# A change to a kernel

A Trainium2 kernel in raw Bass. Each change is traced through the code before it is run; then its result is given, and at the end why.

## The inputs

From the reference program:

~~~python
kernel_name = 'mk_decoder_preln_d2_seqx_r8_9af73f'
~~~

The reference program's inputs, by name, type and shape:

~~~text
x: float32 [64, 64, 128]
ctx_768: float32 [64, 64, 96]
L0_attn_W_in: float32 [512, 128]
L0_attn_conv_w: float32 [256, 1, 4]
L0_attn_conv_b: float32 [256]
L0_attn_W_x: float32 [40, 256]
L0_attn_W_dt: float32 [256, 8]
L0_attn_b_dt: float32 [256]
L0_attn_A_log: float32 [256, 16]
L0_attn_D: float32 [256]
L0_attn_W_out: float32 [128, 256]
L0_xattn_Wq: float32 [128, 128]
L0_xattn_bq: float32 [128]
L0_xattn_Wk: float32 [96, 128]
L0_xattn_bk: float32 [128]
L0_xattn_Wv: float32 [96, 128]
L0_xattn_bv: float32 [128]
L0_xattn_Wo: float32 [128, 128]
L0_xattn_bo: float32 [128]
L0_ffn_Wg: float32 [128, 8]
L0_ffn_W1: float32 [8, 128, 512]
L0_ffn_b1: float32 [8, 512]
L0_ffn_W2: float32 [8, 512, 128]
L0_ffn_b2: float32 [8, 128]
L1_attn_in_proj_weight: float32 [384, 128]
L1_attn_in_proj_bias: float32 [384]
L1_attn_out_proj_weight: float32 [128, 128]
L1_attn_out_proj_bias: float32 [128]
L1_xattn_Wq: float32 [128, 128]
L1_xattn_bq: float32 [128]
L1_xattn_Wk: float32 [96, 128]
L1_xattn_bk: float32 [128]
L1_xattn_Wv: float32 [96, 128]
L1_xattn_bv: float32 [128]
L1_xattn_Wo: float32 [128, 128]
L1_xattn_bo: float32 [128]
L1_ffn_router_w: float32 [8, 128]
L1_ffn_gate_w: float32 [8, 128, 256]
L1_ffn_gate_b: float32 [8, 256]
L1_ffn_up_w: float32 [8, 128, 256]
L1_ffn_up_b: float32 [8, 256]
L1_ffn_down_w: float32 [8, 256, 128]
L1_ffn_down_b: float32 [8, 128]
~~~

## The kernel

This version passes the check below. Parts that the changes do not touch are left out, as marked.

~~~python
import numpy as np
from contextlib import ExitStack
import concourse.bass as bass
from concourse import mybir
BATCH, SEQ, D, DC = 64, 64, 128, 96
TOKENS = BATCH * SEQ
P = 128
GROUP = 512
TILES = GROUP // P
GROUPS = TOKENS // GROUP
EXPERTS = 8
HEADS, HD = 16, 8
LN_EPS = 1e-5
# ... lines 14 to 19 left out
class Count:
    def __init__(self, sem, base=0):
        self.sem, self.base, self.n = sem, base, 0
    def at(self, n):
# ... lines 24 to 28 left out
def linker(eng, count):
    def link(ins):
        count(ins)
        eng.wait_ge(count.sem, count.at(count.n))
        return ins
    return link
def bc(ap, axis, n):
    ap = ap.unsqueeze(axis)
    shape = list(ap.shape)
    shape[axis] = n
# ... lines 39 to 41 left out
class Memory:
    def __init__(self, nc, ctx, prefix):
        self.nc, self.ctx, self.prefix = nc, ctx, prefix
        self.sems = []
    def sb(self, name, shape, dt=F32):
        return self.ctx.enter_context(self.nc.sbuf_tensor(f"{self.prefix}_{name}", shape, dt))
    def ps(self, name, shape):
        return self.ctx.enter_context(self.nc.psum_tensor(f"{self.prefix}_{name}", shape, F32))
    def sem(self, name):
        self.sems.append(self.nc.alloc_semaphore(name=f"{self.prefix}_{name}"))
        return self.sems[-1]
    def clear(self):
        self.nc.clear_and_free_semaphores(self.sems)
        self.nc.all_engine_barrier()
class LayerNorm:
    LINKS = 3
    def __init__(self, m, tiles=TILES):
        self.stats = m.sb("stats", [P, tiles, 6])
        self.sum = m.sb("ln_sum", [P, tiles])
        self.mean = m.sb("ln_mean", [P, tiles])
        self.diff = m.sb("ln_diff", [P, tiles])
        self.m2 = m.sb("ln_m2", [P, tiles])
        self.dm2 = m.sb("ln_dm2", [P, tiles])
        self.var_eps = m.sb("ln_var_eps", [P, tiles])
        self.rstd = m.sb("ln_rstd", [P, tiles])
        self.minus_half = m.sb("ln_minus_half", [P, tiles])
def layer_norm_stats(v, link, x, ln):
    for t in range(TILES):
        ins = v.bn_stats(ln.stats[:, t, :], x[:, t, :])
    link(ins)
    layer_norm_moments(v, link, ln)
def layer_norm_moments(v, link, ln):
    v.tensor_tensor(ln.sum[:, :], ln.stats[:, :, 1], ln.stats[:, :, 4], ALU.add)
    v.tensor_tensor(ln.diff[:, :], ln.stats[:, :, 1], ln.stats[:, :, 4], ALU.subtract)
    link(v.tensor_tensor(ln.m2[:, :], ln.stats[:, :, 2], ln.stats[:, :, 5], ALU.add))
# ... lines 77 to 82 stand in the diff
                              ALU.subtract, ALU.mult)
    return ins
def reach(eng, sem, value):
    if not (isinstance(value, int) and value <= 0):
        eng.wait_ge(sem, value)
def everything(t):
# ... lines 89 to 95 stand in the diff
    EXP_AND_LN = "natural_log_exp_and_others"
    PAD = TAPS - 1
    SEQS = GROUP // SEQ
# ... lines 99 to 103 left out
    HALF = GROUP // 2
    with ExitStack() as ctx:
        m = Memory(nc, ctx, pre)
        ctx.callback(m.clear)
        ident = m.sb("ident", [P, P])
# ... lines 109 to 117 left out
        ln = LayerNorm(m, LANES)
# ... lines 119 to 139 left out
        rows_bc = nc.dram_tensor(f"{pre}_rows_bc", (2, 2 * N, GROUP), F32).ap()
        pA = m.ps("pA", [P, DECAYS, SEQS, SEQ])
        pT = m.ps("pT", [P, 2, 2, 2 * P])
        pY = m.ps("pY", [P, 2, HALF])
        pM = m.ps("pM", [P, 2, GROUP])
# ... lines 145 to 150 stand in the diff
        xd_psum, low_ready, c_psum, c_ready = m.sem("xd_psum"), m.sem("low_ready"), m.sem("c_psum"), m.sem("c_ready")
        bc_ready, bc_out = m.sem("bc_ready"), m.sem("bc_out")
        b_in = [m.sem(f"b_in{i}") for i in range(CHUNKS)]
# ... lines 154 to 159 left out
        y_ready, o_psum, o_done = m.sem("y_ready"), m.sem("o_psum"), m.sem("o_done")
        block = ctx.enter_context(nc.Block())
        NW = 7
        def xg(g):
            return x[:, g * TILES:(g + 1) * TILES, :]
        def lanes(part):
            return slice((0, TILES, 2 * TILES)[part], (TILES, 2 * TILES, LANES)[part])
        def bank(name, g):
            first = {"xT": pM[:, 0, :], "x0": pM[:, 1, :], "x1": pT[:, 0, :, :].rearrange("p a b -> p (a b)"),
# ... lines 169 to 173 left out
            if g == 0 and name in first:
                return first[name]
# ... lines 176 to 179 left out
        def _(sp):
            def load(g, n, sem):
                sp.dma_start(x[:, g * TILES:(g + n) * TILES, :],
                             src.rearrange("(n p) d -> p n d", p=P)[:, g * TILES:(g + n) * TILES, :]
                             ).then_inc(sem, 16)
            load(0, 1, x_first)
            sp.dma_start(conv_w, w[pre + "_conv_w"].rearrange("a b c -> (a b c)").partition_broadcast(P)
                         ).then_inc(taps_in, 16)
            sp.dma_start(everything(w_in_t), w[f"{pre}_w_in_t"]).then_inc(taps_in, 16)
            sp.dma_start(everything(ident), w["ident"]).then_inc(ident_in, 16)
            for buf, name in ((conv_b, "conv_b"), (a_neg, "a_log"), (w_x, "w_x"), (w_dt, "w_dt"), (b_dt, "b_dt"),
                              (d_skip, "d_skip"), (w_out_t, "w_out_t")):
                sp.dma_start(everything(buf), w[f"{pre}_{name}"]).then_inc(w_in, 16)
            load(1, GROUPS - 1, x_rest)
# ... lines 194 to 197 left out
            def load_b(g, i):
                reach(sp, dbx_ready, (g - 1) * N + (i + 1) * PER)
                sp.dma_start(b_sb[:, i * PER:(i + 1) * PER, :],
                             rows_bc[g % 2, i * PER:(i + 1) * PER, :].partition_broadcast(P)).then_inc(b_in[i], 16)
            sp.wait_ge(x_first, 16)
            sp.wait_ge(x_rest, 16)
            for g in range(GROUPS):
# ... lines 205 to 210 stand in the diff
            pool.memset(xnT[:, :, 0:PAD], 0.0).then_inc(consts, 1)
            pool.memset(zeros[:, :], 0.0).then_inc(consts, 1)
            pool.wait_ge(consts, 3)
            def rstd(part):
                at = lanes(part)
                pool.wait_ge(var_ready, part + 1)
                pool.tensor_tensor(ln.rstd[:, at], ln.var_eps[:, at], ln.minus_half[:, at],
                                   ALU.pow).then_inc(rstd_ready, 1)
            def normalised(g):
                pool.wait_ge(rstd_ready, 3)
                pool.wait_ge(xT_psum, g)
                for t in range(TILES):
                    n = g * TILES + t
                    ins = pool.tensor_scalar(xn[:, t, :], xg(g)[:, t, :], ln.mean[:, n:n + 1], ln.rstd[:, n:n + 1],
                                             ALU.subtract, ALU.mult)
                ins.then_inc(xn_ready, 1)
            def soft_fix(g):
                pool.wait_ge(ln_ready, g + 1)
                pool.wait_ge(err_ready, g + 1)
                pool.tensor_tensor(lnv[:, :, :], lnv[:, :, :], e1[:, :, :], ALU.subtract).then_inc(fix_ready, 1)
# ... lines 231 to 249 left out
            rstd(0)
            rstd(1)
            rstd(2)
            pool.wait_ge(b_in[0], 16)
            pool.wait_ge(dbx_ready, 1)
            for k in range(K):
# ... lines 256 to 261 left out
                    gate(c - 1)
                if n == 13 and c + 1 < GROUPS:
                    soft_fix(c + 1)
# ... lines 265 to 270 stand in the diff
            v.wait_ge(consts, 3)
            v.wait_ge(x_first, 16)
            link = linker(v, Count(chain, 0))
            def layer_norm(part):
                if part == 1:
                    v.wait_ge(x_rest, 16)
                at = lanes(part)
                for n in range(at.start, at.stop):
                    ins = v.bn_stats(ln.stats[:, n, :], x[:, n, :])
                link(ins)
                mean_a, mean_b = ln.stats[:, at, 1], ln.stats[:, at, 4]
                v.tensor_tensor(ln.sum[:, at], mean_a, mean_b, ALU.add)
                v.tensor_tensor(ln.diff[:, at], mean_a, mean_b, ALU.subtract)
                link(v.tensor_tensor(ln.m2[:, at], ln.stats[:, at, 2], ln.stats[:, at, 5], ALU.add))
                v.tensor_scalar(ln.mean[:, at], ln.sum[:, at], 0.5, None, ALU.mult)
                v.tensor_scalar(ln.m2[:, at], ln.m2[:, at], 1.0 / D, LN_EPS, ALU.mult, ALU.add)
                link(v.scalar_tensor_tensor(ln.dm2[:, at], ln.diff[:, at], 0.25, ln.diff[:, at], ALU.mult, ALU.mult))
                v.tensor_tensor(ln.var_eps[:, at], ln.m2[:, at], ln.dm2[:, at], ALU.add).then_inc(var_ready, 1)
# ... lines 289 to 295 left out
            def first_products():
                v.wait_ge(ln_ready, 1)
                v.wait_ge(err_ready, 1)
                v.tensor_tensor(lnv[:, :, :], lnv[:, :, :], e1[:, :, :], ALU.subtract).then_inc(fix_ready, 1)
# ... lines 300 to 306 left out
            def normalised(g):
                reach(v, xT_psum, g)
                v.wait_ge(rstd_ready, g + 1)
# ... lines 310 to 315 left out
            def rounding_of_1p(g):
                v.wait_ge(soft_link, 2 * g + 2)
                v.scalar_tensor_tensor(e1[:, :, :], e1p[:, :, :], -1.0, e1[:, :, :], ALU.add,
                                       ALU.subtract).then_inc(err_ready, 1)
# ... lines 320 to 363 left out
            def residual(g):
                v.wait_ge(o_psum, g + 1)
                v.tensor_tensor(xg(g), bank("out", g).rearrange("p (t d) -> p t d", d=D), xg(g),
                                ALU.add).then_inc(o_done, 1)
# ... lines 368 to 373 left out
            v.tensor_scalar(a_neg[:, :, :], a_neg[:, :, :], -1.0, None, ALU.mult).then_inc(setup, 1)
# ... lines 375 to 377 left out
            v.wait_ge(w_in, 16 * NW)
# ... lines 379 to 387 left out
            for k in range(K + 1):
# ... lines 389 to 400 left out
                if c + 1 < GROUPS:
                    if n == 8:
                        rounding_of_1p(c + 1)
                    if n == 12:
# ... lines 405 to 410 stand in the diff
            act.preload_act_table_set(EXP_AND_LN)
            act.wait_ge(consts, 3)
# ... lines 413 to 481 left out
            act.wait_ge(w_in, 16 * NW)
# ... lines 483 to 493 left out
            for k in range(K + 2):
                c, n = k // N, k % N
                if k < K:
                    if n == 0:
                        act.wait_ge(dt_ready, c + 1)
                    if k == 0:
                        act.wait_ge(setup, 1)
# ... lines 501 to 530 left out
        def _(pe):
# ... lines 532 to 633 left out
            def project_out(g, tiles):
                if tiles[0] == 0:
                    pe.wait_ge(y_ready, g + 1)
                    pe.wait_ge(z_ready, 2 * min(g + 3, GROUPS))
                    if g + 2 >= GROUPS:
                        pe.wait_ge(o_done, g)
# ... lines 640 to 649 left out
            pe.wait_ge(w_in, 16 * NW)
# ... lines 651 to 713 left out
def sparse_ffn_phase(nc, pre, w, src, dst, gated):
# ... lines 715 to 721 left out
    LANES = GROUPS * TILES
    slots = nc.dram_tensor(f"{pre}_slots", (E * CAP + BLOCK, ROW), F32).ap()
    answers = nc.dram_tensor(f"{pre}_answers", (2 * TOKENS, D), F32).ap()
    with ExitStack() as ctx:
        m = Memory(nc, ctx, pre)
        ctx.callback(m.clear)
        ident = m.sb("ident", [P, P])
# ... lines 729 to 737 left out
        stats = m.sb("stats", [P, LANES, 6])
        ln_sum, mean, diff, m2, dm2, var_eps, rstd, minus_half = (
# ... lines 740 to 748 left out
        both = m.sb("both", [P, 2, TILES, E], BF16)
# ... lines 750 to 752 left out
        at = m.sb("at", [P, 2, TILES, E])
# ... lines 754 to 763 left out
        before = m.sb("before", [1, BLOCKS])
# ... lines 765 to 776 left out
        bank = m.ps("bank", [P, 8, GROUP])
        T0, L0, R0 = 0, 2, 4
        H0, Y0, X0 = 0, 4, 6
        consts_in, x_first, x_rest = m.sem("consts_in"), m.sem("x_first"), m.sem("x_rest")
        consts, bf_ready, ids_done = m.sem("consts"), m.sem("bf_ready"), m.sem("ids_done")
        var_ready, rstd_ready, xn_ready = m.sem("var_ready"), m.sem("rstd_ready"), m.sem("xn_ready")
# ... lines 783 to 798 left out
        NW = 7
# ... lines 800 to 802 left out
        def _(sp):
            def load(g, n, sem):
                sp.dma_start(x[:, g * TILES:(g + n) * TILES, :],
                             src.rearrange("(n p) d -> p n d", p=P)[:, g * TILES:(g + n) * TILES, :]
                             ).then_inc(sem, 16)
            load(0, 1, x_first)
            for buf, name in ((ident, "ident"), (wr, pre + "_wr"), (rev, "rev"), (tri, "tri"), (region, "region"),
                              (ids, "ids"), (plan, "plan")):
                sp.dma_start(everything(buf), w[name]).then_inc(consts_in, 16)
# ... lines 812 to 849 left out
        def _(pool):
            pool.memset(minus_half[:, :], -0.5).then_inc(consts, 1)
            pool.memset(pad[:, :, 0:D], 0.0).then_inc(consts, 1)
            pool.memset(pad[:, :, D:ROW].bitcast(I32), 2 * TOKENS).then_inc(consts, 1)
# ... lines 854 to 857 left out
            for part, (lo, hi) in enumerate(((0, TILES), (TILES, LANES))):
                pool.wait_ge(var_ready, part + 1)
                pool.tensor_tensor(rstd[:, lo:hi], var_eps[:, lo:hi], minus_half[:, lo:hi],
                                   ALU.pow).then_inc(rstd_ready, 1)
            pool.wait_ge(consts_in, 16 * NW)
# ... lines 863 to 883 left out
        def _(v):
            link = linker(v, Count(chain, 0))
            def layer_norm(lo, hi):
# ... lines 887 to 895 left out
                v.tensor_tensor(var_eps[:, lo:hi], m2[:, lo:hi], dm2[:, lo:hi], ALU.add).then_inc(var_ready, 1)
            def normal(g):
                v.wait_ge(rstd_ready, 1 if g == 0 else 2)
# ... lines 899 to 937 left out
            v.wait_ge(consts_in, 16 * NW)
# ... lines 939 to 1013 left out
        def _(act):
# ... lines 1015 to 1025 left out
            def copy_bT(j):
                act.wait_ge(bT_psum, j + 1)
                reach(act, h_psum, 2 * (j - 1))
                act.activation(xT[:, j % 2, :], bank[:, X0 + j % 2, 0:BLOCK], ACT.Identity).then_inc(bT_ready, 1)
# ... lines 1030 to 1048 left out
        def _(pe):
            pe.wait_ge(consts_in, 16 * NW)
# ... lines 1051 to 1126 left out
class Stage:
# ... lines 1128 to 1131 left out
COLS = HD + 1
HALF = P // 2
LANES = GROUPS * TILES
O_END = 2 * HEADS * COLS
# ... lines 1136 to 1163 stand in the diff
    kT = m.sb("kT", [P, 2, 4, GROUP])
    vd = m.sb("vd", [P, 2, 2 * TILES, HEADS // 2, 2, COLS])
    smax = m.sb("smax", [P, 4, 8])
# ... lines 1167 to 1172 left out
    if guarded:
        nan_sum = m.sb("nan_sum", [P, GROUP])
        nan_col = m.sb("nan_col", [P, 4])
# ... lines 1176 to 1182 stand in the diff
        alt_dram = nc.dram_tensor(f"{pre}_alt_all", (BATCH, D), F32).ap()
        st.alt = alt
        lim_done, s_neg, nan_added, k_sum = m.sem("lim_done"), m.sem("s_neg"), m.sem("nan_added"), m.sem("k_sum")
# ... lines 1186 to 1189 left out
    pS, pPT, pO, pM = bank[:, 0:4, :], bank[:, 4, :], bank[:, 5, :], bank[:, 6:8, :]
    w_in = m.sem("w_in")
    kv_first, kv_rest = m.sem("kv_first"), m.sem("kv_rest")
    consts, setup, bias_psum, bias_ready = m.sem("consts"), m.sem("setup"), m.sem("bias_psum"), m.sem("bias_ready")
    var_ready, rstd_ready, xn_ready = m.sem("var_ready"), m.sem("rstd_ready"), m.sem("xn_ready")
    xT_psum, xnT_ready = m.sem("xT_psum"), m.sem("xnT_ready")
    k_psum, k_ready, q_psum, q_ready = m.sem("k_psum"), m.sem("k_ready"), m.sem("q_psum"), m.sem("q_ready")
    v_psum, v_ready, xb_ready = m.sem("v_psum"), m.sem("v_ready"), m.sem("xb_ready")
    s_psum, max_done, s_used = m.sem("s_psum"), m.sem("max_done"), m.sem("s_used")
    exp_done, pt_psum, pt_ready = m.sem("exp_done"), m.sem("pt_psum"), m.sem("pt_ready")
    pv_psum, o_used, rden_done = m.sem("pv_psum"), m.sem("o_used"), m.sem("rden_done")
    ot_psum, ot_ready, y_psum, y_done = m.sem("ot_psum"), m.sem("ot_ready"), m.sem("y_psum"), m.sem("y_done")
# ... lines 1202 to 1209 stand in the diff
    st.xg = xg
    def sync_loads(sp):
        for buf, name in names[0::2]:
            sp.dma_start(everything(buf), w[name]).then_inc(w_in, 16)
        if not self_attn:
            sp.dma_start(kv[:, 0:GROUP], ctxT[:, 0:GROUP]).then_inc(kv_first, 16)
            sp.dma_start(kv[:, GROUP:TOKENS], ctxT[:, GROUP:TOKENS]).then_inc(kv_rest, 16)
    st.sync_loads = sync_loads
    def rstd(pool, g):
        pool.wait_ge(var_ready, g + 1)
        pool.tensor_tensor(ln.rstd[:, :], ln.var_eps[:, :], ln.minus_half[:, :], ALU.pow).then_inc(rstd_ready, 1)
    def normal(v, g):
        reach(v, xT_psum, g)
        v.wait_ge(rstd_ready, g + 1)
        layer_norm_apply(v, xg(g), ln, xn).then_inc(xn_ready, 1)
    def sync_other_rows(sp):
# ... lines 1226 to 1228 left out
        for half in range(2):
            sp.dma_start(alt[half * HALF:(half + 1) * HALF, :, :],
                         alt_dram.rearrange("(n b) d -> b n d", b=2)[half].partition_broadcast(HALF)
# ... lines 1232 to 1248 stand in the diff
            pool.wait_ge(q_ready, g + 1)
            reach(pool, nan_added, g)
            pool.tensor_tensor(nan_sum[:, :], nan_sum[:, :], qT[:, g, :], ALU.add).then_inc(nan_added, 1)
        pool.wait_ge(bias_ready, 1)
    st.pool_sum_q = pool_sum_q
    def pool_start(pool):
        pool.memset(ln.minus_half[:, :], -0.5).then_inc(consts, 1)
        pool.memset(everything(vd), 0.0).then_inc(consts, 1)
        for hl in range(2):
            pool.wait_ge(consts, 2 + hl)
            pool.memset(vd[hl * HALF:(hl + 1) * HALF, :, :, :, hl, HD:COLS], 1.0).then_inc(consts, 1)
        pool.wait_ge(consts, 4)
        rstd(pool, 0)
        rstd(pool, 1)
        pool.wait_ge(bias_ready, 1)
    st.pool_start = pool_start
    def pool_add_bias(pool, g):
        pool.wait_ge(xn_ready, g + 1)
        if guarded:
# ... lines 1268 to 1272 left out
    st.pool_add_bias, st.pool_rstd, st.normal = pool_add_bias, rstd, normal
# ... lines 1274 to 1277 left out
    def less_max(v, n):
# ... lines 1279 to 1281 left out
        if guarded:
            v.wait_ge(lim_done, n + 1)
            v.scalar_tensor_tensor(out, s, -CLAMP, bc(smax[:, n % 4, :], 2, SEQ), ALU.max,
                                   ALU.subtract).then_inc(s_used, 1)
        else:
            v.wait_ge(max_done, n + 1)
            v.tensor_tensor(out, s, bc(smax[:, n % 4, :], 2, SEQ), ALU.subtract).then_inc(s_used, 1)
# ... lines 1289 to 1300 left out
    def residual(v, g, link=None):
        v.wait_ge(xb_ready, g + 1)
        v.wait_ge(y_psum, g + 1)
        ins = v.tensor_tensor(xg(g), pM[:, 1, :].rearrange("p (t d) -> p t d", d=D), xg(g), ALU.add)
        if guarded:
# ... lines 1306 to 1312 left out
    def layer_norm(v, link, g):
        layer_norm_stats(v, link, xg(g), ln)
        v.tensor_tensor(ln.var_eps[:, :], ln.m2[:, :], ln.dm2[:, :], ALU.add).then_inc(var_ready, 1)
    st.layer_norm = layer_norm
    def vector_start(v, link, x_wait):
# ... lines 1318 to 1321 left out
        v.wait_ge(w_in, 16 * NW)
        v.tensor_scalar(bq_scaled[:, :], bq[:, :], SCALE, None, ALU.mult)
        v.tensor_copy(bv_cols[:, :], bc(bv_col[:, 0], 1, P))
        v.tensor_scalar(bk_masked[:, :], mask[:, :], bk[:, 0:1], None, ALU.mult).then_inc(setup, 1)
# ... lines 1326 to 1328 left out
        normal(v, 1)
        v.wait_ge(bias_psum, 1)
# ... lines 1331 to 1357 stand in the diff
        v.tensor_tensor(bias[:, :], pO[:, 0:D], bo[:, :], ALU.add).then_inc(bias_ready, 1)
    st.vector_start_guarded = vector_start_guarded
    def vector_guard(v, link, i):
        if i == 0:
            v.wait_ge(v_sum, 1)
            v.tensor_scalar(v_mean[:, :], pO[:, P:P + BATCH], bv_col[:, 0:1], None, ALU.add).then_inc(v_mean_ready, 1)
        if i == 1:
            v.wait_ge(alt_psum, 1)
            v.tensor_tensor(alt_rows[:, :], pO[0:BATCH, 2 * P:3 * P], bo[0:BATCH, :], ALU.add).then_inc(alt_ready, 1)
            v.wait_ge(nan_added, GROUPS)
            v.wait_ge(k_sum, 1)
            link(v.scalar_tensor_tensor(nan_sum[:, :], pM[:, 0, :], bk[:, 0:1], nan_sum[:, :], ALU.add, ALU.add))
            link(v.tensor_scalar(nan_sum[:, :], nan_sum[:, :], 0.0, None, ALU.mult))
            v.tensor_reduce(nan_col[:, 0:1], nan_sum[:, :], AX.X, ALU.add).then_inc(nan_ready, 1)
        if i == 2:
            v.wait_ge(flag_psum, 1)
            link(v.tensor_copy(nan_col[:, 1:2], pO[:, 0:1]))
            v.tensor_tensor(nan_mask[:, :], nan_col[:, 1:2], nan_col[:, 1:2], ALU.not_equal).then_inc(mask_ready, 1)
    st.vector_guard = vector_guard
    def vector_softmax(v, i):
        if i < STEPS:
            maximum(v, 2 * i)
            maximum(v, 2 * i + 1)
            if guarded:
# ... lines 1382 to 1394 left out
    def copy_k(act, g, part):
        if part == 0:
            act.wait_ge(k_psum, g + 1)
            reach(act, s_psum, (g - 1) * PER)
        for j in (2 * part, 2 * part + 1):
            ins = act.activation(kT[:, g % 2, j, :], pM[:, 1, :], ACT.Identity, bias=bk_masked[:, j:j + 1],
                                 scale=mask[:, j:j + 1])
        if part == 1:
            ins.then_inc(k_ready, 1)
    def copy_q(act, g):
        act.wait_ge(q_psum, g + 1)
        reach(act, s_psum, (g - 1) * PER)
        act.activation(qT[:, g % QS, :], pM[:, 0, :], ACT.Identity, bias=bq_scaled[:, 0:1],
                       scale=SCALE).then_inc(q_ready, 1)
    def copy_v(act, g):
        act.wait_ge(v_psum, g + 1)
        reach(act, pv_psum, (g - 1) * UNITS)
        for hl in range(2):
            lo, hi = hl * HALF, (hl + 1) * HALF
            ins = act.activation(vd[lo:hi, g % 2, :, :, hl, 0:HD],
                                 pM[lo:hi, 1, :].rearrange("p (t i d) -> p t i d", i=HEADS // 2, d=HD), ACT.Identity)
        ins.then_inc(v_ready, 1)
# ... lines 1417 to 1419 left out
    def exponent(act, n):
        if guarded:
# ... lines 1422 to 1434 left out
    def scalar_start(act):
        for buf, name in names[1::2]:
            act.dma_start(everything(buf), w[name]).then_inc(w_in, 16)
        act.dma_start(bo[:, :], w[pre + "_bo"].partition_broadcast(P)).then_inc(w_in, 16)
    st.scalar_start = scalar_start
    def scalar_first(act):
        act.wait_ge(w_in, 16 * NW)
        act.wait_ge(setup, 1)
        act.wait_ge(consts, 4)
        copy_xT(act, 0)
        copy_k(act, 0, 0)
        copy_k(act, 0, 1)
        copy_q(act, 0)
# ... lines 1448 to 1456 stand in the diff
            act.activation(pt_sb[:, g % 2, :], bank[:, g % 2, :], ACT.Identity).then_inc(xnT_ready, 1)
        for g in range(GROUPS + 1):
            if g < GROUPS:
                turned(g)
            if g >= 1:
# ... lines 1462 to 1470 stand in the diff
        soon = c + 1 < GROUPS
        if between is not None:
            between(act, i)
        if s == 3 and soon:
            if not guarded:
                copy_q(act, c + 1)
            copy_v(act, c + 1)
        if guarded and 0 <= e < STEPS:
# ... lines 1479 to 1481 left out
        if s == 2 and soon:
            copy_k(act, c + 1, 1)
        if 0 <= e < STEPS:
            exponent(act, 2 * e)
        if guarded and 0 <= e < STEPS:
            not_over_zero(act, 2 * e + 1)
        if s == 0 and soon and not guarded:
# ... lines 1489 to 1495 left out
        if s == 1 and soon:
            copy_k(act, c + 1, 0)
    st.scalar_step = scalar_step
    def turn_x(pe, g):
        pe.wait_ge(xn_ready, g + 1)
        reach(pe, ot_ready, g - 2)
        for t in range(TILES):
            ins = pe.transpose(pM[:, 0, t * P:(t + 1) * P], xn[:, t, :], ident[:, :])
        ins.then_inc(xT_psum, 1)
    def kv_of(g, lo, hi):
        return xnT[:, lo:hi] if self_attn else kv[:, g * GROUP + lo:g * GROUP + hi]
    def project_k(pe, g):
# ... lines 1508 to 1514 stand in the diff
    def project_q(pe, g):
        pe.wait_ge(xnT_ready, g + 1)
        pe.matmul(pM[:, 0, :], wq[:, :], xnT[:, :], start=True, stop=True).then_inc(q_psum, 1)
    def project_v(pe, g):
        pe.wait_ge(k_ready, g + 1)
        for b in range(2 * TILES):
            for hl in range(2):
                ins = pe.matmul(pM[hl * HALF:(hl + 1) * HALF, 1, b * HALF:(b + 1) * HALF],
                                kv_of(g, b * SEQ, (b + 1) * SEQ), wv[:, hl, :], start=True, stop=True)
        ins.then_inc(v_psum, 1)
    def scores(pe, i):
        g, pp, h = i // PER, i % PER // 2, i % 2
        if i % PER == 0:
            pe.wait_ge(q_ready, g + 1)
            pe.wait_ge(k_ready, g + 1)
        reach(pe, s_used, 2 * i - 2)
        for pl in range(2):
            for b in range(2):
                for r in (2 * h, 2 * h + 1):
                    t0 = (2 * pp + pl) * P + b * SEQ
                    ins = pe.matmul(pS[b * HALF:(b + 1) * HALF, r, pl * 256:(pl + 1) * 256],
# ... lines 1536 to 1544 left out
    def weights_times_v(pe, n):
# ... lines 1546 to 1551 left out
        for pl in range(2):
            for jj in range(2):
                for b in range(2):
                    j = 2 * r + jj
                    wide = min(3, HEADS // 2 - j)
                    at = pl * HEADS * COLS + j * 2 * COLS
                    ins = pe.matmul(pO[b * HALF:(b + 1) * HALF, at:at + wide * 2 * COLS],
# ... lines 1559 to 1562 left out
    def turn_o(pe, g):
        pe.wait_ge(o_used, 2 * g + 2)
        pe.wait_ge(q_ready, min(g + 3, GROUPS))
        reach(pe, ot_ready, g)
        for t in range(TILES):
            ins = pe.transpose(pM[:, 0, t * P:(t + 1) * P], on[:, g % 2, t, :], ident[:, :])
        ins.then_inc(ot_psum, 1)
    def project_o(pe, g):
# ... lines 1571 to 1573 left out
        for t in range(TILES):
            ins = pe.matmul(pM[:, 1, t * P:(t + 1) * P], oT[:, t * P:(t + 1) * P], wo[:, :], start=True, stop=True)
        ins.then_inc(y_psum, 1)
    def tensor_start(pe):
        pe.wait_ge(w_in, 16 * NW)
        turn_x(pe, 0)
        project_k(pe, 0)
        project_q(pe, 0)
        project_v(pe, 0)
        pe.wait_ge(setup, 1)
        pe.matmul(pO[:, 0:D], bv_cols[:, :], wo[:, :], start=True, stop=True).then_inc(bias_psum, 1)
# ... lines 1585 to 1591 stand in the diff
            for t in range(TILES):
# ... lines 1593 to 1599 stand in the diff
        for g in range(GROUPS + 1):
            if g < GROUPS:
                turned(g)
                sum_k(g)
            if g >= 1:
                pe.wait_ge(xnT_ready, g)
# ... lines 1606 to 1616 stand in the diff
            pe.wait_ge(mean_ready, 1)
            pe.matmul(pO[:, P:P + BATCH], wv_all[:, :], kv_mean[:, :], start=True, stop=True).then_inc(v_sum, 1)
        if i == 1:
            pe.wait_ge(v_mean_ready, 1)
            pe.matmul(pO[0:BATCH, 2 * P:3 * P], v_mean[:, :], wo[:, :], start=True, stop=True).then_inc(alt_psum, 1)
        if i == 2:
            pe.wait_ge(nan_ready, 1)
            pe.wait_ge(alt_ready, 1)
            pe.matmul(pO[:, 0:1], ones[:, :], nan_col[:, 0:1], start=True, stop=True).then_inc(flag_psum, 1)
    def tensor_step(pe, i, others=None):
# ... lines 1627 to 1630 left out
        if i < 2:
            for k in range(3 - i):
                pe.matmul(pPT[:, :], ident[:, :], kT[:, 0, 0, :], start=True, stop=True)
        if guarded:
# ... lines 1635 to 1639 left out
        if s == 3 and soon:
            project_v(pe, c + 1)
# ... lines 1642 to 1667 left out
def dispatch_stage(nc, m, pre, w, att, x, bank, ident, gated):
# ... lines 1669 to 1681 left out
    ln = LayerNorm(m)
# ... lines 1683 to 1690 left out
    both = m.sb("both", [P, 2, TILES, E], BF16)
# ... lines 1692 to 1694 left out
    at = m.sb("at", [P, 2, TILES, E])
# ... lines 1696 to 1705 left out
    earlier = m.sb("earlier", [1, BLOCKS])
# ... lines 1707 to 1714 left out
    consts_in, consts, bf_ready = m.sem("consts_in"), m.sem("consts"), m.sem("bf_ready")
    var_ready, rstd_ready, xn_ready, id_ready = m.sem("var_ready"), m.sem("rstd_ready"), m.sem("xn_ready"), m.sem("id_ready")
# ... lines 1717 to 1725 left out
    NW = len(names)
    xg = att.xg
    def sync_loads(sp):
        for buf, name in names:
            sp.dma_start(everything(buf), w[name]).then_inc(consts_in, 16)
        sp.wait_ge(consts, 3)
        sp.dma_start(slots[E * CAP:E * CAP + BLOCK, :].rearrange("(p s) c -> p s c", s=SUBS),
                     pad[:, :, :]).then_inc(pads_in, 16)
    st.sync_loads = sync_loads
# ... lines 1735 to 1752 left out
    def pool_start(pool):
        pool.memset(ln.minus_half[:, :], -0.5).then_inc(consts, 1)
        pool.memset(pad[:, :, 0:D], 0.0).then_inc(consts, 1)
        pool.memset(pad[:, :, D:ROW].bitcast(I32), 2 * TOKENS).then_inc(consts, 1)
# ... lines 1757 to 1760 left out
        pool.wait_ge(consts_in, 16 * NW)
    st.pool_start = pool_start
    def pool_normal(pool, g):
        pool.wait_ge(var_ready, g + 1)
        pool.tensor_tensor(ln.rstd[:, :], ln.var_eps[:, :], ln.minus_half[:, :], ALU.pow).then_inc(rstd_ready, 1)
        pool.wait_ge(rstd_ready, g + 1)
# ... lines 1767 to 1777 left out
    def vector_normal(v, g):
        v.wait_ge(rstd_ready, g + 1)
# ... lines 1780 to 1795 left out
    def vector_start(v):
        v.wait_ge(consts, 6)
        v.wait_ge(consts_in, 16 * NW)
        v.tensor_copy(tri_bf[:, :], tri[:, :]).then_inc(bf_ready, 1)
    st.vector_start = vector_start
    def stats(v, link, g):
# ... lines 1802 to 1804 left out
        v.tensor_tensor(ln.var_eps[:, :], ln.m2[:, :], ln.dm2[:, :], ALU.add).then_inc(var_ready, 1)
    st.stats = stats
    def logits_read(v, link, g):
# ... lines 1808 to 1810 left out
        v.tensor_tensor(lgs[:, g, :, :], lg, bc(max1[:, :], 2, E), ALU.subtract).then_inc(lg_read, 1)
# ... lines 1812 to 1881 left out
        ins = act.activation(e2[:, :], max2[:, :, :].rearrange("p g t -> p (g t)"), ACT.Exp)
# ... lines 1883 to 1893 left out
    def logits(pe, g):
        pe.wait_ge(xnT_ready, g + 1)
        pe.wait_ge(att.q_ready, min(g + 4, GROUPS))
# ... lines 1897 to 1932 left out
    def tensor_start(pe):
        pe.wait_ge(bf_ready, 1)
        pe.wait_ge(consts_in, 16 * NW)
    st.tensor_start = tensor_start
    return st
def expert_stage(nc, m, pre, w, d, x, bank, ident, ya, gated, homes=None):
# ... lines 1939 to 1944 left out
    H0, Y0, X0 = 0, 4, 6
# ... lines 1946 to 2057 left out
    def copy_bT(act, j):
        act.wait_ge(bT_psum, j + 1)
        reach(act, h_psum, 2 * (j - 1))
        act.activation(xT[:, j % 2, :], bank[:, X0 + j % 2, 0:BLOCK], ACT.Identity).then_inc(bT_ready, 1)
# ... lines 2062 to 2087 left out
    def hidden(pe, j):
        pe.wait_ge(bT_ready, j + 1)
        pe.wait_ge(wblk_in[j % WBUFS], 16 * (j // WBUFS + 1))
        for b in range(2):
            if gated and b == 1:
                reach(pe, gated_done, j - 1)
            else:
                reach(pe, act_done, (j - 1) if gated else 2 * (j - 2) + b + 1)
# ... lines 2096 to 2099 left out
    def output(pe, j):
        if gated:
# ... lines 2102 to 2110 left out
    def tensor_blocks(pe):
# ... lines 2112 to 2114 left out
        for j in range(BLOCKS):
            if j + 2 < BLOCKS:
                turn_block(pe, j + 2)
            if j + 1 < BLOCKS:
                hidden(pe, j + 1)
# ... lines 2120 to 2126 stand in the diff
        ma, mf = Memory(nc, ctx, apre), Memory(nc, ctx, fpre)
        ctx.callback(mf.clear)
# ... lines 2129 to 2139 stand in the diff
                 a.qT[:, :, :].rearrange("p a b -> p (a b)")) if guarded else None
        def ya(g):
            if g < GROUPS // 2:
                whole = a.kT[:, :, :, :].rearrange("p a j c -> p (a j c)")
            else:
                whole = spare[:, 0:TOKENS]
            n = TILES * 2 * D
            lo = g % (GROUPS // 2) * n
            return whole[:, lo:lo + n].rearrange("p (t k d) -> p t k d", k=2, d=D)
        f = expert_stage(nc, mf, fpre, w, d, x, bank, ident, ya, gated, homes)
        block = ctx.enter_context(nc.Block())
        parts = ((0, 1), (1, 1), (2, GROUPS - 2))
        @block.sync
        def _(sp):
            def load(part):
                g, n = parts[part]
                sp.dma_start(x[:, g * TILES:(g + n) * TILES, :],
                             src.rearrange("(n p) d -> p n d", p=P)[:, g * TILES:(g + n) * TILES, :]
# ... lines 2158 to 2165 stand in the diff
            if guarded:
                a.sync_other_rows(sp)
            d.sync_rows(sp)
# ... lines 2169 to 2173 left out
            for g in range(GROUPS):
                sp.wait_ge(f.sum_done, g + 1)
                sp.dma_start(rows(dst, g), a.xg(g)).then_inc(x_out, 16)
            sp.wait_ge(x_out, 16 * GROUPS)
        @block.gpsimd
        def _(pool):
            if guarded:
# ... lines 2181 to 2186 left out
            for i in range(LAST):
                c, s = i // PER, i % PER
                if s == 0 and c < GROUPS and not guarded:
                    a.pool_add_bias(pool, c)
                if s == 0 and in_range(c - 1) and guarded:
# ... lines 2192 to 2204 left out
        def _(v):
# ... lines 2206 to 2215 left out
            for i in range(LAST):
                c, s = i // PER, i % PER
                a.vector_softmax(v, i)
                if guarded:
                    a.vector_guard(v, link, i)
                if s == 0 and in_range(c - 2):
                    a.residual(v, c - 2, link)
                    d.stats(v, link, c - 2)
                if s == 1:
# ... lines 2225 to 2228 left out
                    if c + 2 < GROUPS and not guarded:
                        a.layer_norm(v, link, c + 2)
                if s == 2 and c + 2 < GROUPS and not guarded:
# ... lines 2232 to 2236 left out
            f.vector_blocks(v)
            v.wait_ge(d.weight_ready, 1)
            for g in range(GROUPS):
# ... lines 2240 to 2249 stand in the diff
            d.scalar_exp(act)
            d.scalar_pads(act)
            f.scalar_blocks(act)
# ... lines 2253 to 2256 left out
        def _(pe):
            if guarded:
# ... lines 2259 to 2265 left out
def self_phase(nc, pre, w, src, dst):
    LAST = STEPS + PER + 1
    with ExitStack() as ctx:
        m = Memory(nc, ctx, pre)
        ctx.callback(m.clear)
        x = m.sb("x", [P, LANES, D])
        ident = m.sb("ident", [P, P])
        bank = m.ps("bank", [P, 8, GROUP])
# ... lines 2274 to 2279 left out
        def _(sp):
            def load(part):
                g, n = parts[part]
                for half in range(2):
                    sp.dma_start(x[half * HALF:(half + 1) * HALF, g * TILES:(g + n) * TILES, :],
                                 sequence_rows(src, half, g, n)).then_inc(x_in[part], 16)
# ... lines 2286 to 2289 left out
            for g in range(GROUPS):
                sp.wait_ge(a.y_done, g + 1)
                for half in range(2):
                    sp.dma_start(sequence_rows(dst, half, g, 1),
                                 x[half * HALF:(half + 1) * HALF, g * TILES:(g + 1) * TILES, :]).then_inc(x_out, 16)
            sp.wait_ge(x_out, 16 * 2 * GROUPS)
        @block.gpsimd
        def _(pool):
# ... lines 2298 to 2305 left out
        def _(v):
# ... lines 2307 to 2321 left out
        def _(act):
# ... lines 2323 to 2327 left out
        def _(pe):
            a.tensor_start(pe)
            for i in range(LAST):
                a.tensor_step(pe, i)
# ... lines 2332 to 2340 stand in the diff
    f = {
        "x": i["x"].reshape(TOKENS, D),
        "ctxT": i["ctx_768"].reshape(TOKENS, DC).T,
        "ident": np.eye(P, dtype=np.float32),
        "mask": (np.arange(P)[:, None] // HD % 4 == np.arange(4)[None]).astype(np.float32),
# ... lines 2346 to 2359 left out
    for pre, n in (("X0", "L0_xattn_"), ("X1", "L1_xattn_")):
        f[pre + "_wq"], f[pre + "_wk"], f[pre + "_wo"] = i[n + "Wq"], i[n + "Wk"], i[n + "Wo"]
        f[pre + "_wv"], f[pre + "_bv_col"] = by_parity(i[n + "Wv"]), i[n + "bv"][:, None]
        f[pre + "_bq"], f[pre + "_bk"], f[pre + "_bo"] = i[n + "bq"][:, None], i[n + "bk"][:, None], i[n + "bo"]
# ... lines 2364 to 2401 left out
~~~

## The check

Each version is built for the chip and then run in the instruction-level simulator with its race detector on. The run must end, and the outputs must be finite and agree with the reference within bounds. A version can fail by a data race, a semaphore race, a deadlock, NaN or inf, wrong values, a read of memory that it has not written, or a refusal by the build. The simulator fills memory that was never written with NaN and refuses most reads of bytes that still belong to an earlier tile. The race detector takes semaphore waits and drains, with what follows from them, as order. Queue order serves between TensorE's matmuls and transposes, except in the row-tile case below; on another engine it does not order a compute instruction's write after an earlier compute instruction's read, whatever the distance. It also counts as data races, when nothing orders them, two engines on one PSUM bank and 32-partition quadrant, reads included; two matmuls from different row tiles of one tiling mode into one bank and quadrant; and two Pool instructions in which different Q7 cores both read or both write the same 16 partitions, the cores being counted from each operand's start partition. A wait on an engine's compute instruction covers its earlier compute instructions. Most reads of SBUF or PSUM bytes last written under another tensor's name are refused, padding included.

## Change 1, to the kernel above

~~~diff
--- before.py
+++ after.py
@@ -77,6 +77,19 @@
     v.tensor_scalar(ln.mean[:, :], ln.sum[:, :], 0.5, None, ALU.mult)
     v.tensor_scalar(ln.m2[:, :], ln.m2[:, :], 1.0 / D, LN_EPS, ALU.mult, ALU.add)
     link(v.scalar_tensor_tensor(ln.dm2[:, :], ln.diff[:, :], 0.25, ln.diff[:, :], ALU.mult, ALU.mult))
+def group_stats(v, link, ln, x, lo, hi):
+    at = slice(lo * TILES, hi * TILES)
+    for n in range(lo * TILES, hi * TILES):
+        ins = v.bn_stats(ln.stats[:, n, :], x[:, n, :])
+    link(ins)
+    mean_a, mean_b = ln.stats[:, at, 1], ln.stats[:, at, 4]
+    v.tensor_tensor(ln.sum[:, at], mean_a, mean_b, ALU.add)
+    v.tensor_tensor(ln.diff[:, at], mean_a, mean_b, ALU.subtract)
+    link(v.tensor_tensor(ln.m2[:, at], ln.stats[:, at, 2], ln.stats[:, at, 5], ALU.add))
+    v.tensor_scalar(ln.mean[:, at], ln.sum[:, at], 0.5, None, ALU.mult)
+    v.tensor_scalar(ln.m2[:, at], ln.m2[:, at], 1.0 / D, LN_EPS, ALU.mult, ALU.add)
+    link(v.scalar_tensor_tensor(ln.dm2[:, at], ln.diff[:, at], 0.25, ln.diff[:, at], ALU.mult, ALU.mult))
+    return v.tensor_tensor(ln.var_eps[:, at], ln.m2[:, at], ln.dm2[:, at], ALU.add)
 def layer_norm_apply(v, x, ln, xn):
     for t in range(TILES):
         ins = v.tensor_scalar(xn[:, t, :], x[:, t, :], ln.mean[:, t:t + 1], ln.rstd[:, t:t + 1],
@@ -89,7 +102,7 @@
     return t[tuple(slice(None) for _ in t.shape)]
 def sequence_rows(dram, half, g, n):
     return dram.rearrange("(s t u) d -> u s t d", u=2, t=BATCH // 2)[half, :, bass.ds(g * TILES, n * TILES), :]
-def mamba_phase(nc, pre, w, src, x):
+def mamba_phase(nc, pre, w, src, x, early):
     N = 16
     RANK = 8
     TAPS = 4
@@ -145,6 +158,7 @@
         (w_in, x_first, x_rest, consts, chain, setup, a_exp, a_clear) = [
             m.sem(k) for k in ("w_in", "x_first", "x_rest", "consts", "chain", "setup", "a_exp", "a_clear")]
         ident_in, taps_in, taps_ready = m.sem("ident_in"), m.sem("taps_in"), m.sem("taps_ready")
+        early_in, next_var, next_rstd = m.sem("early_in"), m.sem("next_var"), m.sem("next_rstd")
         var_ready, rstd_ready, xn_ready = m.sem("var_ready"), m.sem("rstd_ready"), m.sem("xn_ready")
         xT_psum, xnT_ready, z_psum, z_ready = m.sem("xT_psum"), m.sem("xnT_ready"), m.sem("z_psum"), m.sem("z_ready")
         xs_psum, zg_ready, xs_ready = m.sem("xs_psum"), m.sem("zg_ready"), m.sem("xs_ready")
@@ -205,6 +219,9 @@
                 send_rows(g)
                 for i in range(CHUNKS):
                     load_b(g, i)
+                if g == 1:
+                    early.load(sp, early_in)
+            sp.wait_ge(early_in, 16 * early.loads)
         @block.gpsimd
         def _(pool):
             pool.memset(ln.minus_half[:, :], -0.5).then_inc(consts, 1)
@@ -265,6 +282,12 @@
                 if n == 15 and c + 1 < GROUPS:
                     make_u(c + 1)
             gate(GROUPS - 1)
+            first = slice(0, early.POWERS * TILES)
+            pool.memset(early.ln.minus_half[:, :], -0.5).then_inc(consts, 1)
+            pool.wait_ge(consts, 4)
+            pool.wait_ge(next_var, 1)
+            pool.tensor_tensor(early.ln.rstd[:, first], early.ln.var_eps[:, first], early.ln.minus_half[:, first],
+                               ALU.pow).then_inc(next_rstd, 1)
         @block.vector
         def _(v):
             v.memset(pA[:, :, :, 0:1], 0.0).then_inc(a_clear, 1)
@@ -405,6 +428,9 @@
                         make_dt(c + 1)
             skip_first(GROUPS - 1)
             skip_last(GROUPS - 1)
+            v.wait_ge(o_done, GROUPS - 1)
+            group_stats(v, link, early.ln, x, 0, early.POWERS).then_inc(next_var, 1)
+            group_stats(v, link, early.ln, x, early.POWERS, early.STATS).then_inc(next_var, 1)
             residual(GROUPS - 1)
         @block.scalar
         def _(act):
@@ -1136,28 +1162,52 @@
 SLOTS = 6
 def in_range(g):
     return 0 <= g < GROUPS
-def attention_stage(nc, m, pre, w, x, bank, ident, ctxT=None, guarded=False):
+class EarlyInputs:
+    STATS, POWERS = GROUPS - 1, 4
+    def __init__(self, m, pre, w, ctxT):
+        self.ln = LayerNorm(m, LANES)
+        self.kv = m.sb("kv", [DC, TOKENS])
+        self.ctxT = ctxT
+        self.bo_row, self.bo = w[pre + "_bo"], m.sb("bo", [P, D])
+        sizes = (("wq", [D, P]), ("wk", [DC, P]), ("wv", [DC, 2, HALF]), ("wo", [P, D]), ("bq", [P, 1]), ("bk", [P, 1]),
+                 ("bv_col", [P, 1]), ("wv_all", [DC, P]))
+        self.buf = {k: m.sb(k, shape) for k, shape in sizes}
+        self.src = {k: w[f"{pre}_{k}"] for k, shape in sizes}
+        for k, shape in (("mask", [P, 4]), ("ident", [P, P])):
+            self.buf[k], self.src[k] = m.sb(k, shape), w[k]
+        self.loads = len(self.buf) + 2
+    def load(self, eng, sem):
+        for k in self.buf:
+            eng.dma_start(everything(self.buf[k]), self.src[k]).then_inc(sem, 16)
+        eng.dma_start(self.bo[:, :], self.bo_row.partition_broadcast(P)).then_inc(sem, 16)
+        eng.dma_start(self.kv[:, :], self.ctxT).then_inc(sem, 16)
+def attention_stage(nc, m, pre, w, x, bank, ident, ctxT=None, guarded=False, early=None):
     self_attn = ctxT is None
     C = D if self_attn else DC
     SCALE = float(HD) ** -0.5
     st = Stage()
-    wq = m.sb("wq", [D, P])
-    wk = m.sb("wk", [C, P])
-    wv = m.sb("wv", [C, 2, HALF])
-    wo = m.sb("wo", [P, D])
-    bq = m.sb("bq", [P, 1])
-    bk = m.sb("bk", [P, 1])
-    bv_col = m.sb("bv_col", [P, 1])
-    bo = m.sb("bo", [P, D])
+    if guarded:
+        wq, wk, wv, wo, bq, bk, bv_col, mask, wv_all = (early.buf[k] for k in (
+            "wq", "wk", "wv", "wo", "bq", "bk", "bv_col", "mask", "wv_all"))
+        bo = early.bo
+    else:
+        wq = m.sb("wq", [D, P])
+        wk = m.sb("wk", [C, P])
+        wv = m.sb("wv", [C, 2, HALF])
+        wo = m.sb("wo", [P, D])
+        bq = m.sb("bq", [P, 1])
+        bk = m.sb("bk", [P, 1])
+        bv_col = m.sb("bv_col", [P, 1])
+        bo = m.sb("bo", [P, D])
+        mask = m.sb("mask", [P, 4])
     bq_scaled = m.sb("bq_scaled", [P, 1])
     bk_masked = m.sb("bk_masked", [P, 4])
-    mask = m.sb("mask", [P, 4])
     bv_cols = m.sb("bv_cols", [P, P])
     bias = m.sb("bias", [P, D])
-    kv = None if self_attn else m.sb("kv", [C, TOKENS])
+    kv = early.kv if guarded else None if self_attn else m.sb("kv", [C, TOKENS])
     QS = GROUPS if guarded else 2
     CLAMP = 10000.0
-    ln = LayerNorm(m, LANES if guarded else TILES)
+    ln = early.ln if guarded else LayerNorm(m)
     xn = None if guarded else m.sb("xn", [P, TILES, D])
     xnT = None if guarded else m.sb("xnT", [D, GROUP])
     qT = m.sb("qT", [P, QS, GROUP])
@@ -1176,7 +1226,6 @@
         nan_mask = m.sb("nan_mask", [P, 1])
         ones = m.sb("ones", [P, P])
         kv_mean = m.sb("kv_mean", [C, BATCH])
-        wv_all = m.sb("wv_all", [C, P])
         v_mean = m.sb("v_mean", [P, BATCH])
         alt_rows = m.sb("alt_rows", [BATCH, D])
         alt = m.sb("alt", [P, LANES, D])
@@ -1202,8 +1251,6 @@
     st.o_used, st.y_done, st.xnT_ready, st.ot_ready, st.q_ready = o_used, y_done, xnT_ready, ot_ready, q_ready
     names = [(wq, pre + "_wq"), (wk, pre + "_wk"), (wv, pre + "_wv"), (wo, pre + "_wo"),
              (bq, pre + "_bq"), (bk, pre + "_bk"), (mask, "mask"), (bv_col, pre + "_bv_col"), (ident, "ident")]
-    if guarded:
-        names += [(wv_all, pre + "_wv_all")]
     NW = len(names) + 1
     def xg(g):
         return x[:, g * TILES:(g + 1) * TILES, :]
@@ -1232,17 +1279,16 @@
                          ).then_inc(alt_in, 16)
     st.sync_other_rows = sync_other_rows
     def pool_start_guarded(pool):
-        pool.memset(ln.minus_half[:, :], -0.5).then_inc(consts, 1)
+        late = slice(early.POWERS * TILES, LANES)
+        pool.wait_ge(var_ready, 1)
+        pool.tensor_tensor(ln.rstd[:, late], ln.var_eps[:, late], ln.minus_half[:, late], ALU.pow).then_inc(rstd_ready, 1)
         pool.memset(nan_sum[:, :], 0.0).then_inc(consts, 1)
         pool.memset(ones[:, :], 1.0).then_inc(consts, 1)
-        pool.wait_ge(consts, 3)
-        pool.wait_ge(var_ready, 1)
-        pool.tensor_tensor(ln.rstd[:, :], ln.var_eps[:, :], ln.minus_half[:, :], ALU.pow).then_inc(rstd_ready, 1)
         pool.memset(everything(vd), 0.0).then_inc(consts, 1)
         for hl in range(2):
-            pool.wait_ge(consts, 4 + hl)
+            pool.wait_ge(consts, 3 + hl)
             pool.memset(vd[hl * HALF:(hl + 1) * HALF, :, :, :, hl, HD:COLS], 1.0).then_inc(consts, 1)
-        pool.wait_ge(consts, 6)
+        pool.wait_ge(consts, 5)
     st.pool_start_guarded = pool_start_guarded
     def pool_sum_q(pool):
         for g in range(GROUPS):
@@ -1331,27 +1377,23 @@
         v.tensor_tensor(bias[:, :], pO[:, 0:D], bo[:, :], ALU.add).then_inc(bias_ready, 1)
     st.vector_start = vector_start
     def small_constants(v):
-        v.wait_ge(w_in, 16 * NW)
+        if not guarded:
+            v.wait_ge(w_in, 16 * NW)
         v.tensor_scalar(bq_scaled[:, :], bq[:, :], SCALE, None, ALU.mult)
         v.tensor_copy(bv_cols[:, :], bc(bv_col[:, 0], 1, P))
         v.tensor_scalar(bk_masked[:, :], mask[:, :], bk[:, 0:1], None, ALU.mult).then_inc(setup, 1)
     def vector_start_guarded(v, link):
-        for n in range(LANES):
-            ins = v.bn_stats(ln.stats[:, n, :], x[:, n, :])
-        link(ins)
-        layer_norm_moments(v, link, ln)
-        v.tensor_tensor(ln.var_eps[:, :], ln.m2[:, :], ln.dm2[:, :], ALU.add).then_inc(var_ready, 1)
+        group_stats(v, link, ln, x, early.STATS, GROUPS).then_inc(var_ready, 1)
         small_constants(v)
-        v.wait_ge(rstd_ready, 1)
         for g in range(GROUPS):
+            if g == early.POWERS:
+                v.wait_ge(rstd_ready, 1)
             reach(v, xT_psum, g - 1)
             for t in range(TILES):
                 n = g * TILES + t
                 ins = v.tensor_scalar(on[:, g % 2, t, :], x[:, n, :], ln.mean[:, n:n + 1], ln.rstd[:, n:n + 1],
                                       ALU.subtract, ALU.mult)
             ins.then_inc(xn_ready, 1)
-        v.wait_ge(kv_first, 16)
-        v.wait_ge(kv_rest, 16)
         link(v.tensor_reduce(kv_mean[:, :], kv[:, :].rearrange("c (b k) -> c b k", k=SEQ), AX.X, ALU.add))
         v.tensor_scalar(kv_mean[:, :], kv_mean[:, :], 1.0 / SEQ, None, ALU.mult).then_inc(mean_ready, 1)
         v.wait_ge(bias_psum, 1)
@@ -1448,9 +1490,7 @@
         copy_v(act, 0)
     st.scalar_first = scalar_first
     def scalar_first_guarded(act):
-        act.wait_ge(w_in, 16 * NW)
         act.wait_ge(setup, 1)
-        act.wait_ge(consts, 6)
         def turned(g):
             act.wait_ge(xT_psum, g + 1)
             reach(act, q_psum, g - 1)
@@ -1462,9 +1502,11 @@
                 act.wait_ge(q_psum, g)
                 act.activation(qT[:, g - 1, :], bank[:, 2 + (g - 1) % 2, :], ACT.Identity, bias=bq_scaled[:, 0:1],
                                scale=SCALE).then_inc(q_ready, 1)
-        copy_k(act, 0, 0)
-        copy_k(act, 0, 1)
-        copy_v(act, 0)
+            if g in (2, 3):
+                copy_k(act, 0, g - 2)
+            if g == 6:
+                act.wait_ge(consts, 5)
+                copy_v(act, 0)
     st.scalar_first_guarded = scalar_first_guarded
     def scalar_step(act, i, between=None):
         c, s, e = i // PER, i % PER, i - 1
@@ -1508,7 +1550,8 @@
         if self_attn:
             pe.wait_ge(xnT_ready, g + 1)
         else:
-            pe.wait_ge(kv_first if g == 0 else kv_rest, 16)
+            if not guarded:
+                pe.wait_ge(kv_first if g == 0 else kv_rest, 16)
         reach(pe, y_done, g - 2)
         reach(pe, v_ready, g)
         pe.matmul(pM[:, 1, :], wk[:, :], kv_of(g, 0, GROUP), start=True, stop=True).then_inc(k_psum, 1)
@@ -1585,7 +1628,6 @@
         pe.wait_ge(bias_ready, 1)
     st.tensor_start = tensor_start
     def tensor_start_guarded(pe):
-        pe.wait_ge(w_in, 16 * NW)
         def turned(g):
             pe.wait_ge(xn_ready, g + 1)
             reach(pe, xnT_ready, g - 1)
@@ -1593,7 +1635,6 @@
                 ins = pe.transpose(bank[:, g % 2, t * P:(t + 1) * P], on[:, g % 2, t, :], ident[:, :])
             ins.then_inc(xT_psum, 1)
         def sum_k(g):
-            pe.wait_ge(kv_first if g == 0 else kv_rest, 16)
             ins = pe.matmul(pM[:, 0, :], wk[:, :], kv_of(g, 0, GROUP), start=(g == 0), stop=(g == GROUPS - 1))
             if g == GROUPS - 1:
                 ins.then_inc(k_sum, 1)
@@ -1606,11 +1647,14 @@
                 reach(pe, q_ready, g - 2)
                 pe.matmul(bank[:, 2 + (g - 1) % 2, :], wq[:, :], pt_sb[:, (g - 1) % 2, :], start=True, stop=True
                           ).then_inc(q_psum, 1)
-        project_k(pe, 0)
-        pe.wait_ge(setup, 1)
-        pe.matmul(pO[:, 0:D], bv_cols[:, :], wo[:, :], start=True, stop=True).then_inc(bias_psum, 1)
-        project_v(pe, 0)
+            if g == 1:
+                project_k(pe, 0)
+            if g == 4:
+                pe.wait_ge(setup, 1)
+                pe.matmul(pO[:, 0:D], bv_cols[:, :], wo[:, :], start=True, stop=True).then_inc(bias_psum, 1)
+                project_v(pe, 0)
         pe.wait_ge(bias_ready, 1)
+        pe.wait_ge(q_ready, GROUPS)
     st.tensor_start_guarded = tensor_start_guarded
     def tensor_guard(pe, i):
         if i == 0:
@@ -2120,7 +2164,7 @@
             output(pe, j)
     st.tensor_blocks = tensor_blocks
     return st
-def cross_expert_phase(nc, apre, fpre, w, src, dst, ctxT, gated, x=None):
+def cross_expert_phase(nc, apre, fpre, w, src, dst, ctxT, gated, x=None, early=None):
     LAST = STEPS + 14
     guarded = not gated
     with ExitStack() as ctx:
@@ -2129,11 +2173,11 @@
         ctx.callback(ma.clear)
         if not guarded:
             x = ma.sb("x", [P, LANES, D])
-        ident = ma.sb("ident", [P, P])
+        ident = early.buf["ident"] if guarded else ma.sb("ident", [P, P])
         bank = ma.ps("bank", [P, 8, GROUP])
         x_in = [ma.sem(f"x_in{i}") for i in range(3)]
         chain, x_out = ma.sem("chain"), ma.sem("x_out")
-        a = attention_stage(nc, ma, apre, w, x, bank, ident, ctxT, guarded)
+        a = attention_stage(nc, ma, apre, w, x, bank, ident, ctxT, guarded, early)
         spare = a.alt[:, :, :].rearrange("p n d -> p (n d)") if guarded else ma.sb("spare", [P, TOKENS])
         d = dispatch_stage(nc, mf, fpre, w, a, x, bank, ident, gated)
         homes = (a.s_sb[:, :, :].rearrange("p a b -> p (a b)"), a.pt_sb[:, :, :].rearrange("p a b -> p (a b)"),
@@ -2158,8 +2202,7 @@
                              ).then_inc(x_in[part], 16)
             if not guarded:
                 load(0)
-            a.sync_loads(sp)
-            if not guarded:
+                a.sync_loads(sp)
                 load(1)
                 load(2)
             d.sync_loads(sp)
@@ -2240,10 +2283,10 @@
                 f.vector_sum(v, link, g, d.weight)
         @block.scalar
         def _(act):
-            a.scalar_start(act)
             if guarded:
                 a.scalar_first_guarded(act)
             else:
+                a.scalar_start(act)
                 a.scalar_first(act)
             for i in range(LAST):
                 a.scalar_step(act, i, d.scalar_turned)
@@ -2332,9 +2375,11 @@
 def decoder_program(nc, w, y):
     between = [nc.dram_tensor(f"x_{i}", (TOKENS, D), F32).ap() for i in range(2)]
     with ExitStack() as ctx:
-        x = Memory(nc, ctx, "L0").sb("x", [P, LANES, D])
-        mamba_phase(nc, "M", w, w["x"], x)
-        cross_expert_phase(nc, "X0", "F0", w, None, between[0], w["ctxT"], gated=False, x=x)
+        m = Memory(nc, ctx, "L0")
+        x = m.sb("x", [P, LANES, D])
+        early = EarlyInputs(m, "X0", w, w["ctxT"])
+        mamba_phase(nc, "M", w, w["x"], x, early)
+        cross_expert_phase(nc, "X0", "F0", w, None, between[0], w["ctxT"], gated=False, x=x, early=early)
     self_phase(nc, "S1", w, between[0], between[1])
     cross_expert_phase(nc, "X1", "F1", w, between[1], y, w["ctxT"], gated=True)
 def layouts(i):
~~~

### Trace

**1. Hunks in order.**
- `group_stats`: new Vector helper over lanes `lo*TILES:hi*TILES` of a LayerNorm.
- `mamba_phase` takes `early`; new semaphores `early_in`, `next_var`, `next_rstd`.
- mamba SP: `early.load` at g == 1, and a final wait on `early_in`.
- mamba Pool tail: memset of `early.ln.minus_half`, `pow` on the first 16 lanes.
- mamba Vector tail: two `group_stats` before `residual(7)`.
- `EarlyInputs`: kv, bo, ten other buffers and a LayerNorm; `attention_stage` takes them when guarded; `wv_all` and its name move.
- `pool_start_guarded`: late `pow` first, consts counts lowered by one.
- `vector_start_guarded`: stats of group 7 only, rstd wait at g == 4, kv waits gone.
- `scalar_first_guarded` and `tensor_start_guarded`: k, v and bias work moved into the group loops; `w_in` waits gone; new `q_ready` wait.
- `cross_expert_phase`, `decoder_program`: plumbing; guarded loads dropped.

**2. The early loads.** Does the wait match? `sizes` has 8 entries, mask and ident make 10, so `self.loads = len(self.buf) + 2` is 12. `load` issues 10 + bo + kv = 12 DMAs of 16. SP waits for 192, the full sum, so no partial count is trusted. `load` itself has no wait and cannot stall SP. Each destination has its source's shape: kv is [96, 4096] against `ctxT`, wv [96, 2, 64], bo goes by `partition_broadcast`. kv, previously filled in two pieces, is now filled in one. All names read later (`early.buf[...]`, `early.bo`, `early.kv`) are the ones written.

**3. Stats in the mamba tail.** GROUPS is 8, TILES 4, STATS 7, POWERS 4. The first call covers lanes 0..15, the second 16..27, which is groups 0..6 of x. x is rewritten by `residual(g)`, which increments `o_done`. `v.wait_ge(o_done, GROUPS - 1)` asks for 7, the increments of residuals 0..6, and `residual(7)` comes after. That residuals 0..6 stand earlier is in left-out loop lines, but the only residual printed after the loop is 7. Group 7 is not read here. The Trainium skill's vector page says a same-engine read-after-write needs a semaphore, so the helper's chain matters: bn_stats is linked before the means are read; m2 is linked, covering sum and diff; dm2 is linked, covering the in-place m2; then var_eps. Each read has its wait.

**4. Pool tail in mamba.** Three Pool memsets bring consts to 3, matched by `pool.wait_ge(consts, 3)`. The fourth is the new memset, and `pool.wait_ge(consts, 4)` holds before `minus_half` is read. Could the extra increment spoil waits for 3? It is later on the same engine and those waits are `>=`. `next_var` >= 1 comes from the first stats call; the second increment is later on the same engine. SBUF-only operands suit Pool. Can Pool and Vector block each other? `gate(7)` stands before the Pool wait, and the new Vector lines wait only on `o_done` and its own chain. No cycle.

**5. Crossing the phase.** `next_rstd` has no waiter, and the second `next_var` has none either. Does anything order rstd lanes 0..15 (Pool) before Vector's read in the next phase, and var_eps lanes 16..27 (Vector) before Pool's? Between them stand the Block's end and `m.clear`, whose last line is `self.nc.all_engine_barrier()`. Those must already order completed work: the final `residual(7)` writes x and reads PSUM with no printed waiter on o_done = 8, and the next phase uses that x at once and reuses the bank memory. The DMA-written weights are additionally behind SP's wait for 192. Closed by the barrier.

**6. Guarded Pool counts.** Increments are now nan_sum 1, ones 2, vd 3, half 0 → 4, half 1 → 5. Waits are 3 before half 0, 4 before half 1, 5 at the end. The `pow` on lanes 16..31 waits for `var_ready` 1, posted after group 7's var_eps; its `minus_half` was filled over all lanes in the earlier phase. ACT's old `consts` 6 becomes 5 before `copy_v`, the only ACT start write into vd. `ones` is read by PE after `nan_ready`, which follows `nan_added` from Pool after its wait for 5. Dispatch's `consts, 6` is its own semaphore.

**7. Guarded Vector.** `group_stats(..., 7, 8)` fills lanes 28..31. `small_constants` then posts setup without waiting on anything. Groups 0..3 use mean and rstd from mamba; at g = 4 `rstd_ready` 1 is awaited, and Pool needs only `var_ready`. `reach(v, xT_psum, g - 1)` still guards the two `on` slots: at g = 2 it asks for 1, at g = 7 for 6.

**8. PE against ACT, run by hand.** PE g = 0: transpose to bank 0, sum_k in bank 6. g = 1: transpose to bank 1, q after `xnT_ready` 1 into bank 2, then `project_k` into bank 7, `k_psum` 1. g = 2: q needs `xnT_ready` 2. g = 3: `xnT_ready` 3 and `q_ready` 1. g = 4: `xnT_ready` 4, `q_ready` 2, then setup, bias in bank 5, then `project_v` waits `k_ready` 1.

ACT: g = 2 does `q_psum` 2, then copy_k part 0. g = 3 needs `xT_psum` 4 and `q_psum` 3, both issued by PE at or before g = 3, then copy_k part 1 posts `k_ready`. None of that needs PE past the `project_v` wait. ACT g = 4 needs `xT_psum` 5, issued before that wait; g = 6 waits `v_psum` 1, issued at PE g = 4, and consts 5. At g = 8 PE needs `xnT_ready` 8 and `q_ready` 6, which ACT reaches after `copy_v`. No deadlock.

**9. PSUM sharing.** Bank 7: ACT reads only after `k_psum`, PE's v write waits `k_ready`, ACT's v read waits `v_psum`, and `project_k(1)` has `reach(pe, v_ready, g)`. Bank 6 holds the open sum_k group; does a `start=True` in bank 7 clear its bits? The PSUM page limits the cleared zero region to the output's own 2 KiB bank, so no. Vector reads bank 6 after `k_sum`, posted at g = 7. Bank 5: Vector reads after `bias_psum`, and later PE writes follow `bias_ready`.

Banks 2 and 3 are the dangerous ones. Formerly `project_v`'s `k_ready` wait came after every ACT q copy; now `k_ready` arrives early, and `scores(0)` and `scores(1)` ask only `q_ready` 1 and `k_ready` 1 before writing banks 0..3. The added `pe.wait_ge(q_ready, GROUPS)` asks for all 8 copies first. Banks 0 and 1 are covered by `xnT_ready` 8.

**10. Removed waits.** `w_in`, `kv_first` and `kv_rest` are unposted when guarded; the printed guarded paths no longer wait on them (`project_k` has `if not guarded`). Unguarded paths keep loads and waits: `a.sync_loads(sp)` after `load(0)`, `a.scalar_start(act)` before `scalar_first`. `wv_all` is undefined there but read only in `tensor_guard`. A stray guarded wait in left-out lines cannot be judged.

**11. Space.** During mamba about 16 KiB of kv plus some 5 KiB of other buffers per partition are new; the total cannot be formed since mamba's allocations are left out. In X0 the buffers mostly moved. Early memory is released before `self_phase`.

**12. Weighing.** No fault is found. The riskiest new access is `scores` over banks 2 and 3 while ACT copies q; `pe.wait_ge(q_ready, GROUPS)` closes it. What remains is the unseen SBUF total in mamba and left-out waits. The forecast is a pass.

Verdict before the run: it passes the check (chance of passing: 83 in 100).

### Result

The version passed the check. It also gave the right result on a Trainium2 chip.

## Why change 1 passed

A near version failed with a data race:

~~~text
PsumBankConflict: PSUM bank conflict (core 0): PE WRITE(X0_bank) and the earlier Activation READ(X0_bank) both use PSUM bank 2, partitions 0-31, and nothing orders them: the earlier instruction is Activation instruction #658 and engine PE is only synchronized with Activation instructions through #657.
Prior Instruction I-9629 : ACT Activation wait:S[X0_q_psum]>=7 out=[dt.float32@X0_qT_set+3072:[[4096, 128], [1, 512]]] in=[dt.float32@X0_bank_set+1024:[[4096, 128], [1, 512]], dt.float32@X0_bq_scaled_set:[[1, 128], [1, 1]], 0.3535533905932738, 0] func=ActivationFunctionType.Identity  update:S[X0_q_ready]++1
[cut]
~~~

From that version to this one:

~~~diff
--- before.py
+++ after.py
@@ -1655,4 +1655,5 @@
                 project_v(pe, 0)
         pe.wait_ge(bias_ready, 1)
+        pe.wait_ge(q_ready, GROUPS)
     st.tensor_start_guarded = tensor_start_guarded
     def tensor_guard(pe, i):
~~~

The place most likely to break is the handover of banks 2 and 3 from the query projection to the scores. In `scalar_first_guarded` ACT reads `bank[:, 2 + (g - 1) % 2, :]` into `qT` and posts `q_ready`. The change moves `copy_k` and `copy_v` into that loop, so the last query copies now come after `k_ready` and `v_ready`. At its start `scores` waits only for `q_ready` 1 and `k_ready` 1, then writes `pS`, which is `bank[:, 0:4, :]`. In the kernel before, `copy_k` stood after every query copy on ACT, so PE's wait on `k_ready` in `project_v` also covered those reads.

`pe.wait_ge(q_ready, GROUPS)` restores that order: all eight copies have finished before PE goes on. The near version differs by this line alone. Its message names a PE write of `X0_bank` in bank 2 against an ACT read that waited for `X0_q_psum` >= 7, the copy of group 6 (bank 2 + 6 % 2 = 2), with PE synchronised only one ACT instruction short. The writing PE instruction is cut; it is likely a score matmul. The rule is the check's and the PSUM page's: two engines on one bank and quadrant must be ordered.

The trace in hindsight. The forecast was right, and step 9 decided it: it named banks 2 and 3, the early `k_ready`, and the line that closes it. The near version's message confirms that danger.

Step 8 slips at "which ACT reaches after `copy_v`": that holds for `xnT_ready` 8, but ACT posts `q_ready` 6 at g = 6 just before `copy_v`. The finding of no deadlock is unaffected.

Step 3 rested on left-out loop lines for residuals 0..6, step 5 on the barrier in `clear` and the Block's end, step 10 on left-out guarded lines, and step 11 formed no total. The pass settles the space doubt and, for this build and check, those unseen waits.

To carry over. When copies out of PSUM are interleaved with other work on one engine, check whether a semaphore that used to be posted after all of them is now posted early, and whether the next writer of those banks still waits for the last copy.
